# A change to a kernel

A Trainium2 kernel in Tile. Each change is traced through the code before it is run; then its result is given, and at the end why.

## The inputs

The reference program's inputs, by name, type and shape:

~~~text
L0_attn_x: float32 [16, 512, 128]
L0_attn_Wq: float32 [128, 128]
L0_attn_bq: float32 [128]
L0_attn_Wk: float32 [128, 128]
L0_attn_bk: float32 [128]
L0_attn_Wv: float32 [128, 128]
L0_attn_bv: float32 [128]
L0_attn_Wo: float32 [128, 128]
L0_attn_bo: float32 [128]
L0_ffn_gate_w: float32 [8, 128]
L0_ffn_w1: float32 [8, 512, 128]
L0_ffn_w2: float32 [8, 128, 512]
L0_ffn_w3: float32 [8, 512, 128]
~~~

## The kernel

This version passes the check below.

~~~python
import math
from contextlib import ExitStack
import concourse.bass as bass
import concourse.tile as tile
from concourse import mybir
from concourse._compat import with_exitstack
from concourse.masks import make_identity
F32 = mybir.dt.float32
F32R = mybir.dt.float32r
BF16 = mybir.dt.bfloat16
AF = mybir.ActivationFunctionType
ALU = mybir.AluOpType
AX = mybir.AxisListType
P = 128
NHEADS = 16
DK = 8
NG = 4
HR = 32
NPC = 3
HV = 32
GROUPS = (3, 4, 4, 3, 2)
SPG = max(GROUPS)
BIG = 3.0e38
LEAD = 21
LN_EPS = 1e-5
DEN_MIN = 1e-9
JITTER2 = 0.02
@with_exitstack
def post_ln_layer(
    ctx: ExitStack,
    tc: tile.TileContext,
    x: bass.AP,
    wqT: bass.AP,
    bq: bass.AP,
    wkT: bass.AP,
    bk: bass.AP,
    wvT: bass.AP,
    bv: bass.AP,
    woT: bass.AP,
    bo: bass.AP,
    gateT: bass.AP,
    w1T: bass.AP,
    w2T: bass.AP,
    w3T: bass.AP,
    out: bass.AP,
):
    nc = tc.nc
    B, L, D = x.shape
    E, F = w1T.shape[1], w1T.shape[2]
    NT = L // P
    NFC = F // P
    SCALE = 1.0 / math.sqrt(DK)
    assert D == P and L == 512 and NT == 4
    const = ctx.enter_context(tc.tile_pool(name="const", bufs=1))
    work = ctx.enter_context(tc.tile_pool(name="work", bufs=2))
    small = ctx.enter_context(tc.tile_pool(name="small", bufs=2))
    ps = ctx.enter_context(tc.tile_pool(name="ps", bufs=1, space=bass.MemoryType.PSUM))
    group = ctx.enter_context(tc.tile_pool(name="group", bufs=3))
    dram = ctx.enter_context(tc.tile_pool(name="dram", bufs=2, space=bass.MemoryType.DRAM))
    banks = ps.tile([P, 8, 512], F32, name="banks")
    SCORES, MAXIMA, HIDDEN, ELSE, AV = 0, 2, 4, 6, 7
    freed = {k: 0 for k in range(AV)}
    held = []
    shared = [True]
    dealt = [0]
    def age(*ks):
        return min(dealt[0] - freed[k] if k in freed else -1 for k in ks)
    def take(k):
        del freed[k]
        return k
    def release(*ks):
        for k in ks:
            assert k not in freed
            freed[k] = dealt[0]
    def take_pair(home):
        if shared[0] and (home != HIDDEN or AV in freed):
            home = max((SCORES, MAXIMA, HIDDEN), key=lambda k: age(k, k + 1))
        k = home
        return take(k), take(k + 1)
    def pair(ks):
        return banks[:, ks[0] : ks[1] + 1, :]
    def one(dtype=F32):
        def worth(k):
            return age(k, k ^ 1) - 800 if k < ELSE else min(age(k), 800)
        k = max((k for k in sorted(freed) if shared[0] or k >= ELSE), key=worth)
        held.append(take(k))
        bank = banks[:, k, :]
        return bank if dtype == F32 else bank.bitcast(dtype)
    def mm(out, lhsT, rhs, start=True, stop=True):
        nc.tensor.matmul(out, lhsT, rhs, start=start, stop=stop)
        dealt[0] += 2 * rhs.shape[-1]
    class Counted:
        ISSUE = 150
        walked = 0
        def __getattr__(self, name):
            op = getattr(nc.vector, name)
            def counted(*args, **kwargs):
                wide = max(a[:].free_size() for a in args if hasattr(a, "shape"))
                self.walked += wide * (7 if name == "reciprocal" else 1) + self.ISSUE
                return op(*args, **kwargs)
            return counted
    dve = Counted()
    def turned(out, src, identity):
        nc.tensor.transpose(out, src, identity)
        dealt[0] += P
    ident = const.tile([P, P], F32, name="ident")
    make_identity(nc, ident)
    xts = {}
    def load_x(b):
        xt = work.tile([P, NT, D], F32, tag="xt", name=f"xt{b}")
        nc.sync.dma_start(xt, x[b].rearrange("(p t) d -> p t d", t=NT))
        xts[b] = xt
    load_x(0)
    dense = const.tile([P, 4, D], F32, name="dense")
    for i, w in enumerate((wqT, wkT, wvT, woT)):
        nc.sync.dma_start(dense[:, i, :], w)
    gate = const.tile([P, E], F32, name="gate")
    nc.sync.dma_start(gate, gateT)
    bvb = const.tile([P, D], F32, name="bvb")
    nc.sync.dma_start(bvb, bv.partition_broadcast(P))
    bob = const.tile([P, D], F32, name="bob")
    nc.sync.dma_start(bob, bo.partition_broadcast(P))
    bqk = const.tile([P, 2], F32, name="bqk")
    for i, bias in enumerate((bq, bk)):
        nc.sync.dma_start(bqk[:, i : i + 1], bias.rearrange("(d o) -> d o", o=1))
    NOPS = 3
    qts, kts, mts = [], [], []
    for i in range(NOPS):
        qts.append(const.tile([P, 2, L], F32R, name=f"qt{i}"))
        kts.append(const.tile([P, 2, L], F32R, name=f"kt{i}"))
        mts.append(const.tile([P, 2, L], BF16, name=f"mt{i}"))
    ones_b = const.tile([P, P], BF16, name="ones_b")
    nc.gpsimd.memset(ones_b, 1.0)
    ident_b = const.tile([P, P], BF16, name="ident_b")
    dve.tensor_copy(ident_b, ident)
    keymask = const.tile([P, 1], F32, name="keymask")
    dve.memset(keymask, 1.0)
    dve.memset(keymask[0:1, :], 0.0)
    vaugs = []
    for i in range(2):
        va = const.tile([P, NT, NHEADS, HV], F32, name=f"vaug{i}")
        nc.gpsimd.memset(va, 0.0)
        nc.gpsimd.memset(va[:, :, :, 16:18], 2.0)
        dve.tensor_scalar(
            va[:, 0, :, 17:18], va[:, 0, :, 17:18], keymask, None, ALU.mult
        )
        vaugs.append(va)
    revidx = const.tile([P, E], F32, name="revidx")
    for e in range(E):
        dve.memset(revidx[:, e : e + 1], float(E - e))
    mhalf = const.tile([P, NT], F32, name="mhalf")
    dve.memset(mhalf, -0.5)
    WROW = 2 * F + NFC * D
    wcat = dram.tile([E * P, WROW], F32, name="wcat")
    def concat_weights(e, part):
        rows = wcat.rearrange("(e p) c -> p e c", p=P)
        w = (w1T, w3T, w2T.rearrange("p e c d -> p e (c d)"))[part]
        nc.sync.dma_start(rows[:, e, part * F : (part + 1) * F], w[:, e, :])
    def tiles_of(cap):
        return 2 * cap // P + E - 1
    CAP = SPG * L
    JT = CAP // P
    KT = tiles_of(CAP)
    ZW = 260
    before = const.tile([P, P], F32, name="before")
    nc.gpsimd.memset(before, 1.0)
    nc.gpsimd.affine_select(
        before, before, pattern=[[1, P]], compare_op=ALU.is_gt, fill=0.0, base=0,
        channel_multiplier=-1,
    )
    zeros = const.tile([P, ZW], F32, name="zeros")
    nc.gpsimd.memset(zeros, 0.0)
    ones = const.tile([P, P], F32, name="ones")
    nc.gpsimd.memset(ones, 1.0)
    ones8 = const.tile([P, E], F32, name="ones8")
    dve.memset(ones8, 1.0)
    zero8 = const.tile([P, E], F32, name="zero8")
    dve.memset(zero8, 0.0)
    edge = const.tile([P, JT], F32, name="edge")
    for j in range(JT):
        dve.memset(edge[:, j : j + 1], float(j * P))
    kidx = const.tile([P, KT], F32, name="kidx")
    for k in range(KT):
        dve.memset(kidx[:, k : k + 1], float(k))
    pidx_i = const.tile([P, 1], mybir.dt.int32, name="pidx_i")
    nc.gpsimd.iota(pidx_i, pattern=[[0, 1]], base=0, channel_multiplier=1)
    pidx = const.tile([P, 1], F32, name="pidx")
    dve.tensor_copy(pidx, pidx_i)
    def transposed(dst, src_tiles):
        for t, s in enumerate(src_tiles):
            turned(dst[:, t * P : (t + 1) * P], s, ident)
    XW = D + 2
    YROWS = SPG * NT * P * 2
    token = const.tile([P, SPG, NT], F32, name="token")
    dve.tensor_scalar_mul(token[:, 0, 0:1], pidx, float(2 * NT))
    for t in range(1, NT):
        dve.tensor_scalar_add(token[:, 0, t : t + 1], token[:, 0, 0:1], float(2 * t))
    for i in range(1, SPG):
        dve.tensor_scalar_add(token[:, i, :], token[:, 0, :], float(i * P * NT * 2))
    nobody = const.tile([P, KT], F32, name="nobody")
    dve.tensor_scalar(nobody, kidx, float(P), float(YROWS), ALU.mult, ALU.add)
    dve.tensor_scalar_add(nobody, nobody, pidx)
    def layernorm(dst, z, tag):
        st = small.tile([P, NT, 6], F32, tag="lnst", name=f"lnst{tag}")
        mv = small.tile([P, NT, 2], F32, tag="lnmv", name=f"lnmv{tag}")
        for t in range(NT):
            dve.bn_stats(st[:, t, :], z[:, t, :])
            yield MORE
        for t in range(NT):
            dve.bn_aggr(mv[:, t, :], st[:, t, :])
        rs = small.tile([P, NT], F32, tag="lnrs", name=f"lnrs{tag}")
        dve.tensor_scalar_add(rs, mv[:, :, 1], LN_EPS)
        nc.gpsimd.tensor_tensor(rs, rs, mhalf, ALU.pow)
        yield REST
        yield None
        off = small.tile([P, NT], F32, tag="lnoff", name=f"lnoff{tag}")
        dve.scalar_tensor_tensor(off, mv[:, :, 0], -1.0, rs, ALU.mult, ALU.mult)
        for t in range(NT):
            if t > 0:
                yield TURN
            nc.scalar.activation(
                dst[:, t, 0:D], z[:, t, :], AF.Identity, bias=off[:, t : t + 1],
                scale=rs[:, t : t + 1],
            )
    ONE = "one"
    PAIR = "pair"
    TURN = "turn"
    POOL = "pool"
    NOW = "now"
    REST = "rest"
    LONG = "long"
    MORE = "more"
    SCORE = 680
    qkrows, xTs, vas, xbs, nms, oTs = {}, {}, {}, {}, {}, {}
    def project(b):
        xt = xts[b]
        yield ONE
        pt = one()
        transposed(pt, [xt[:, t, :] for t in range(NT)])
        xT = work.tile([P, L], F32, tag="xT", name=f"xT{b}")
        nc.scalar.copy(xT, pt)
        xTs[b] = xT
        qkrows[b] = [
            dram.tile([NHEADS, HR, L], F32, tag=f"{n}row", name=f"{n}row{b}") for n in "qk"
        ]
        for i, rows in enumerate(qkrows[b]):
            yield ONE
            qk = one()
            mm(qk, dense[:, i, :], xT)
            hi = work.tile([P, L], F32R, tag=f"hi{i}", name=f"hi{i}_{b}", bufs=1)
            nc.scalar.activation(hi, qk, AF.Identity, bias=bqk[:, i : i + 1])
            lo = work.tile([P, L], F32R, tag=f"lo{i}", name=f"lo{i}_{b}", bufs=1)
            dve.scalar_tensor_tensor(
                lo, qk, bqk[:, i : i + 1], hi.bitcast(F32), ALU.add, ALU.subtract
            )
            for r, src in enumerate(((hi, lo, lo, hi), (hi, lo, hi, lo))[i]):
                nc.sync.dma_start(rows[:, DK * r : DK * r + DK, :], src.bitcast(F32))
    def values(b):
        yield ONE
        xt, xT = xts.pop(b), xTs.pop(b)
        xb = work.tile([P, NT, D], F32, tag="xb", name=f"xb{b}", bufs=3)
        nc.gpsimd.tensor_tensor(
            xb, xt, bob.unsqueeze(1).to_broadcast([P, NT, D]), ALU.add
        )
        va = vaugs[b % 2]
        for h in range(2):
            if h == 1:
                yield LONG
            pv, ts = one(), slice(2 * h, 2 * h + 2)
            for t in range(2):
                mm(
                    pv[:, t * D : (t + 1) * D], xT[:, (2 * h + t) * P : (2 * h + t + 1) * P],
                    dense[:, 2, :],
                )
            dve.tensor_tensor(
                va[:, ts, :, 0:DK],
                pv[:, 0 : 2 * D].rearrange("p (t h d) -> p t h d", t=2, d=DK),
                bvb.rearrange("p (h d) -> p h d", d=DK).unsqueeze(1).to_broadcast([P, 2, NHEADS, DK]),
                ALU.add,
            )
        nc.gpsimd.tensor_copy(va[:, 1:NT, :, DK : 2 * DK], va[:, 1:NT, :, 0:DK])
        nc.gpsimd.tensor_scalar(
            va[:, 0, :, DK : 2 * DK], va[:, 0, :, 0:DK], keymask, None, ALU.mult
        )
        xbs[b], vas[b] = xb, va
    def operands(b, half):
        return tuple(o[(2 * b + half) % NOPS] for o in (qts, kts, mts))
    def load_operands(b, half):
        for o, rows in zip(operands(b, half), qkrows[b]):
            nc.sync.dma_start(
                o.bitcast(F32),
                rows[8 * half : 8 * half + 8, :, :].rearrange("(s j) r l -> (j r) s l", j=4),
            )
    def maxima(b, n):
        half, s, t, m = n // 16, n // 8 % 2, n // 2 % 4, (n + LEAD + 1) % 2
        qt, kt, _ = operands(b, half)
        if n % 16 == 0:
            nms[b, half] = small.tile([P, NT, 2, 4], F32, tag="nm", name=f"nm{b}_{half}")
        ks = take_pair(MAXIMA)
        pm = pair(ks)
        for u in range(2):
            at = slice(HR * (2 * m + u), HR * (2 * m + u + 1))
            nc.tensor.matmul(
                pm[:, u, :], qt[at, s, t * P : (t + 1) * P], kt[at, s, :], start=True, stop=True
            )
        dealt[0] += SCORE // 2
        return ks, nms[b, half][:, t, s, 2 * m : 2 * m + 2]
    def reduce_maxima(ks, nm):
        dve.tensor_reduce(nm, pair(ks), AX.X, ALU.max, negate=True)
        release(*ks)
    def put_maxima(b, half):
        yield NOW
        nm = nms.pop((b, half)).rearrange("p t s j -> p t j s")
        pc = small.tile([P, NT, 4, NPC, 2], BF16, tag="pc", name=f"pc{b}_{half}")
        for r in range(NPC):
            nc.gpsimd.tensor_copy(pc[:, :, :, r, :], nm)
            if r < NPC - 1:
                rest = small.tile([P, NT, 4, 2], F32, tag="rest", name=f"rest{b}_{half}_{r}")
                nc.gpsimd.tensor_tensor(rest, nm, pc[:, :, :, r, :], ALU.subtract)
                nm = rest
        yield REST
        yield ONE
        n = 8 * NPC
        pm = one(BF16)
        for t in range(NT):
            turned(
                pm[0:n, t * P : (t + 1) * P],
                pc[:, t, :, :, :].rearrange("p j r s -> p (j r s)"), ident_b,
            )
        mT = work.tile([n, L], BF16, tag="mT", name=f"mT{b}_{half}", bufs=1)
        nc.scalar.copy(mT, pm[0:n, 0:L])
        mt = operands(b, half)[2]
        for j in range(4):
            nc.sync.dma_start(
                mt[HR * j : HR * j + NPC, :, :], mT[2 * NPC * j : 2 * NPC * (j + 1), :]
            )
    exs = {}
    def scores(b, n):
        g, c, m = n // 8, n // 2 % 4, n % 2
        qt, kt, mt = operands(b, g // 2)
        ks = take_pair(SCORES)
        pc = pair(ks)
        for first in (True, False):
            for u in range(2):
                at = HR * (2 * m + u)
                if first:
                    nc.tensor.matmul(
                        pc[:, u, :], ones_b[at : at + NPC, :], mt[at : at + NPC, g % 2, :],
                        start=True, stop=False,
                    )
                else:
                    nc.tensor.matmul(
                        pc[:, u, :], kt[at : at + HR, g % 2, c * P : (c + 1) * P],
                        qt[at : at + HR, g % 2, :], start=False, stop=True,
                    )
            if first:
                yield
        dealt[0] += SCORE // 2
        yield ks
    def exponentials(b, n, ks):
        ex = work.tile([P, 2, L], F32, tag="ex", name=f"ex{b}_{n}", bufs=4)
        nc.scalar.activation(ex, pair(ks), AF.Exp, scale=SCALE)
        release(*ks)
        exs[b, n] = ex
    def weighted(b, n):
        g, c = n // 8, n // 2 % 4
        av, ex = banks[:, AV, :], (exs.pop((b, n)), exs.pop((b, n + 1)))
        for j in range(4):
            nc.tensor.matmul(
                av[32 * j : 32 * j + 32, :], vas[b][:, c, 4 * g + j, :], ex[j // 2][:, j % 2, :],
                start=(c == 0), stop=(c == NT - 1),
            )
        dealt[0] += 2 * L
        if c == NT - 1:
            oT = work.tile([P, L], F32, tag="oT", name=f"oT{b}_{g}", bufs=5)
            nc.scalar.copy(oT, av)
            oTs[b, g] = oT
    def after_attention(b, grp):
        at = work.tile([P, NT, D], F32, tag="turned", name=f"at{b}")
        aw = work.tile([P, NT, NHEADS, 18], F32, tag="aw", name=f"aw{b}", bufs=1)
        for t in range(NT):
            yield ONE
            po = one()
            transposed(po, [oTs[b, g][:, t * P : (t + 1) * P] for g in range(NG)])
            nc.scalar.copy(aw[:, t, :, :], po.rearrange("p (h r) -> p h r", r=HV)[:, :, 0:18])
        yield None
        n = NT * NHEADS
        heads = aw.rearrange("p t h r -> p (t h) r")
        dve.scalar_tensor_tensor(
            heads[:, :, 17], heads[:, :, 16], DEN_MIN, heads[:, :, 17], ALU.mult, ALU.max
        )
        den = small.tile([P, n, 2], F32, tag="den", name=f"den{b}")
        for h in range(2):
            yield MORE
            some = slice(h * n // 2, (h + 1) * n // 2)
            dve.reciprocal(den[:, some, :], heads[:, some, 16:18])
        both = work.tile([P, n, 2, DK], F32, tag="wide", name=f"both{b}")
        for t in range(NT):
            some = slice(t * NHEADS, (t + 1) * NHEADS)
            (dve if tail[0] else nc.gpsimd).tensor_tensor(
                both[:, some, :, :],
                heads[:, some, 0:16].rearrange("p h (s d) -> p h s d", d=DK),
                den[:, some, :].unsqueeze(3).to_broadcast([P, NHEADS, 2, DK]),
                ALU.mult,
            )
            nc.gpsimd.tensor_tensor(
                at[:, t, :].rearrange("p (h d) -> p h d", d=DK), both[:, some, 0, :],
                both[:, some, 1, :], ALU.add,
            )
        for _ in range(2 if tail[0] else 4):
            yield REST
        yield ONE
        pa = one()
        transposed(pa, [at[:, t, :] for t in range(NT)])
        aT = work.tile([P, L], F32, tag="turned", name=f"aT{b}")
        nc.scalar.copy(aT, pa)
        z = work.tile([P, NT, D], F32, tag="z", name=f"z{b}", bufs=4)
        xb = xbs.pop(b)
        for h in range(2):
            yield LONG
            pa, ts = one(), slice(2 * h, 2 * h + 2)
            for t in range(2):
                mm(
                    pa[:, t * D : (t + 1) * D], aT[:, (2 * h + t) * P : (2 * h + t + 1) * P],
                    dense[:, 3, :],
                )
            dve.tensor_tensor(
                z[:, ts, :], pa[:, 0 : 2 * D].rearrange("p (t d) -> p t d", d=D), xb[:, ts, :], ALU.add
            )
        yield None
        x1 = work.tile([P, NT, XW], F32, tag="x1", name=f"x1_{b}")
        nc.gpsimd.tensor_copy(x1[:, :, D], token[:, b - grp.first, :])
        yield from layernorm(x1, z, f"a{b}")
        nc.scalar.dma_start(
            grp.x1[b - grp.first].rearrange("p (t d) -> p t d", d=D), x1[:, :, 0:D]
        )
        yield ONE
        px = one()
        transposed(px, [x1[:, t, 0:D] for t in range(NT)])
        x1T = work.tile([P, L], F32, tag="turned", name=f"x1T{b}")
        nc.scalar.copy(x1T, px)
        yield from route(b, x1, x1T, grp)
        if b == grp.first + grp.size - 1:
            yield None
            yield from plan(grp)
            ready.append(grp)
    class Group:
        def __init__(self, g):
            self.g, self.size, self.first = g, GROUPS[g], sum(GROUPS[:g])
            self.cap = self.size * L
            self.tiles = tiles_of(self.cap)
            self.puts = f"puts{g}"
            self.gets = f"gets{g}"
            self.xg = xgs[g % 2][0 : E * self.cap, :]
            self.yd = dram.tile([YROWS + tiles_of(CAP) * P, D], F32, tag="yd", name=f"yd{g}")
            self.x1 = dram.tile([SPG, P, NT * D], F32, tag="x1d", name=f"x1d{g}", bufs=3)
            self.wts = group.tile([P, SPG, 2, NT], F32, tag="wts", name=f"wts{g}")
            self.count = zero8
            self.at = {}
            self.last = False
    xgs = []
    for i in range(2):
        xgs.append(dram.tile([E * CAP, XW], F32, name=f"xg{i}", bufs=1))
    CLEARS = 32
    def clear(i, part):
        rows = E * CAP // CLEARS
        wide = rows * XW // P
        nc.sync.dma_start(
            xgs[i][part * rows : (part + 1) * rows, :]
            .rearrange("(p r) d -> p (r d)", p=P).rearrange("p (n c) -> p n c", c=ZW),
            zeros.unsqueeze(1).to_broadcast([P, wide // ZW, ZW]),
        )
    def route(b, x1, x1T, grp):
        i = b - grp.first
        quick = i == grp.size - 1
        eng = dve if quick else nc.gpsimd
        yield ONE
        pg = one()
        for t in range(NT):
            mm(pg[:, t * E : (t + 1) * E], x1T[:, t * P : (t + 1) * P], gate)
        lg = small.tile([P, 2, NT, E], F32, tag="lg", name=f"lg{b}")
        nc.scalar.copy(lg[:, 0, :, :], pg[:, 0 : NT * E].rearrange("p (t e) -> p t e", e=E))
        mx = small.tile([P, 2, NT], F32, tag="mx", name=f"mx{b}")
        oh = small.tile([P, 2, NT, E], F32, tag="oh", name=f"oh{b}")
        ix = small.tile([P, 2, NT], F32, tag="ix", name=f"ix{b}")
        wide = [P, NT, E]
        for s in range(2):
            yield None
            if s == 1:
                dve.scalar_tensor_tensor(
                    lg[:, 1, :, :], oh[:, 0, :, :], -BIG, lg[:, 0, :, :], ALU.mult, ALU.add
                )
            dve.tensor_reduce(mx[:, s, :], lg[:, s, :, :], AX.X, ALU.max)
            yield MORE
            eq = small.tile(wide, F32, tag="eq", name=f"eq{b}_{s}")
            dve.tensor_tensor(
                eq, lg[:, s, :, :], mx[:, s, :].unsqueeze(2).to_broadcast(wide), ALU.is_equal
            )
            dve.tensor_tensor(eq, eq, revidx.unsqueeze(1).to_broadcast(wide), ALU.mult)
            yield MORE
            dve.tensor_reduce(ix[:, s, :], eq, AX.X, ALU.max)
            dve.tensor_tensor(
                oh[:, s, :, :], eq, ix[:, s, :].unsqueeze(2).to_broadcast(wide), ALU.is_equal
            )
        yield None
        nc.gpsimd.tensor_copy(x1[:, :, D + 1], ix[:, 0, :])
        ab = small.tile(wide, F32, tag="ab", name=f"ab{b}")
        dve.scalar_tensor_tensor(
            ab, lg[:, 0, :, :], -1.0, lg[:, 0, :, :], ALU.mult, ALU.max
        )
        fac = small.tile([P, 2, NT, E], F32, tag="fac", name=f"fac{b}")
        for s in range(2):
            dve.tensor_tensor(
                fac[:, s, :, :], ab, mx[:, s, :].unsqueeze(2).to_broadcast(wide), ALU.max
            )
        yield None
        dif = small.tile([P, 2 * NT, E], F32, tag="dif", name=f"dif{b}")
        dve.tensor_tensor(
            dif,
            mx.rearrange("p s t -> p (s t)").unsqueeze(2).to_broadcast([P, 2 * NT, E]),
            lg.rearrange("p s t e -> p (s t) e"),
            ALU.subtract,
        )
        keep = small.tile([P, 2 * NT, E], F32, tag="keep", name=f"keep{b}")
        dve.scalar_tensor_tensor(
            keep, fac.rearrange("p s t e -> p (s t) e"), JITTER2, dif, ALU.mult, ALU.is_ge
        )
        ez = small.tile([P, 2 * NT, E], F32, tag="ez", name=f"ez{b}")
        nc.scalar.activation(ez, dif, AF.Exp, scale=-1.0)
        yield None
        dve.tensor_tensor(ez, ez, keep, ALU.mult)
        sm = small.tile([P, 2 * NT], F32, tag="sm", name=f"sm{b}")
        dve.tensor_reduce(sm, ez, AX.X, ALU.add)
        dve.reciprocal(sm, sm)
        yield MORE
        dve.scalar_tensor_tensor(
            ez, oh.rearrange("p s t e -> p (s t) e"), 0.5,
            sm.unsqueeze(2).to_broadcast([P, 2 * NT, E]), ALU.mult, ALU.mult,
        )
        dve.tensor_reduce(
            grp.wts[:, i, :, :], ez.rearrange("p (s t) e -> p s t e", s=2), AX.X, ALU.add
        )
        sel = small.tile(wide, F32, tag="sel", name=f"sel{b}")
        eng.tensor_tensor(sel, oh[:, 0, :, :], oh[:, 1, :, :], ALU.add)
        yield ONE
        flat = sel.rearrange("p t e -> p (t e)")
        n = NT * E
        pk = one()
        mm(pk[:, 0:n], before, flat)
        mm(pk[:, n : 2 * n], ones, flat)
        pre = small.tile([P, 2, NT, E], F32, tag="pre", name=f"pre{b}")
        nc.scalar.copy(pre, pk[:, 0 : 2 * n].rearrange("p (s t e) -> p s t e", s=2, e=E))
        yield None
        rank = small.tile([P, NT + 1, E], F32, tag="rank", name=f"rank{b}")
        eng.tensor_copy(rank[:, 0, :], grp.count)
        for t in range(NT):
            if t % 2 == 1 and quick:
                yield MORE
            eng.tensor_tensor(
                rank[:, t + 1, :], rank[:, t, :], pre[:, 1, t, :], ALU.add
            )
        grp.count = rank[:, NT, :]
        full = small.tile(wide, F32, tag="full", name=f"full{b}")
        eng.tensor_tensor(
            full, rank[:, 0:NT, :], pre[:, 0, :, :], ALU.add
        )
        if quick:
            yield None
        own = small.tile([P, 2, NT, E], F32, tag="own", name=f"own{b}")
        for s in range(2):
            eng.tensor_tensor(own[:, s, :, :], oh[:, s, :, :], full, ALU.mult)
        if quick:
            yield MORE
        else:
            yield REST
            yield REST
            yield None
        rk = small.tile([P, 2, NT], F32, tag="rk", name=f"rk{b}")
        dve.tensor_reduce(rk, own, AX.X, ALU.add)
        slot = small.tile([P, 2, NT], F32, tag="slot", name=f"slot{b}")
        dve.tensor_scalar(
            slot, ix, -float(grp.cap), float(E * grp.cap), ALU.mult, ALU.add
        )
        sloti = small.tile([P, 2, NT], mybir.dt.int32, tag="sloti", name=f"sloti{b}")
        dve.tensor_tensor(sloti, slot, rk, ALU.add)
        for t in range(NT):
            for s in range(2):
                yield POOL
                put = nc.gpsimd.indirect_dma_start(
                    out=grp.xg, out_offset=bass.IndirectOffsetOnAxis(ap=sloti[:, s, t : t + 1], axis=0),
                    in_=x1[:, t, :], in_offset=None,
                    bounds_check=E * grp.cap - 1, oob_is_err=True,
                )
                tc.declare_no_dep(put.ins, group=grp.puts, reason="rows of different tokens")
                tc.add_to_no_dep_group(grp.puts, put.ins)
    def plan(grp):
        g, I32 = grp.g, mybir.dt.int32
        JT, KT = grp.cap // P, grp.tiles
        full = small.tile([P, E, JT], F32, tag="pl_full", name=f"pl_full{g}")
        dve.tensor_tensor(
            full, grp.count.unsqueeze(2).to_broadcast([P, E, JT]),
            edge[:, 0:JT].unsqueeze(1).to_broadcast([P, E, JT]), ALU.is_gt,
        )
        num = small.tile([P, E], F32, tag="pl_num", name=f"pl_num{g}")
        dve.tensor_reduce(num, full, AX.X, ALU.add)
        end = small.tile([P, E], F32, tag="pl_end", name=f"pl_end{g}")
        dve.tensor_tensor_scan(end, ones8, num, 0.0, ALU.mult, ALU.add)
        yield None
        past = small.tile([P, KT, E], F32, tag="pl_past", name=f"pl_past{g}")
        wide = [P, KT, E]
        dve.tensor_tensor(
            past, kidx[:, 0:KT].unsqueeze(2).to_broadcast(wide), end.unsqueeze(1).to_broadcast(wide), ALU.is_ge
        )
        ek = small.tile([P, KT], F32, tag="pl_ek", name=f"pl_ek{g}")
        dve.tensor_reduce(ek, past, AX.X, ALU.add)
        step = small.tile([P, E], F32, tag="pl_step", name=f"pl_step{g}")
        dve.tensor_scalar_mul(step, grp.count, -1.0)
        dve.tensor_tensor(step[:, 0 : E - 1], step[:, 0 : E - 1], grp.count[:, 1:E], ALU.add)
        steps = small.tile([P, KT, E], F32, tag="pl_steps", name=f"pl_steps{g}", bufs=1)
        dve.tensor_tensor(steps, past, step.unsqueeze(1).to_broadcast(wide), ALU.mult)
        own = small.tile([P, KT], F32, tag="pl_own", name=f"pl_own{g}")
        dve.tensor_reduce(own, steps, AX.X, ALU.add)
        yield None
        dve.tensor_tensor(past, past, num.unsqueeze(1).to_broadcast(wide), ALU.mult)
        jk = small.tile([P, KT], F32, tag="pl_jk", name=f"pl_jk{g}")
        dve.tensor_reduce(jk, past, AX.X, ALU.add)
        dve.tensor_tensor(jk, kidx[:, 0:KT], jk, ALU.subtract)
        dve.tensor_scalar_min(ek, ek, float(E - 1))
        dve.tensor_scalar_min(jk, jk, float(JT - 1))
        yield None
        grp.rows = group.tile([P, 2 * KT], I32, tag="rows", name=f"rows{g}")
        rows = grp.rows.rearrange("p (k s) -> p k s", s=2)
        dve.tensor_scalar_mul(rows[:, :, 0], ek, float(P))
        dve.tensor_scalar_mul(jk, jk, float(P))
        dve.scalar_tensor_tensor(rows[:, :, 1], ek, float(grp.cap), jk, ALU.mult, ALU.add)
        dve.tensor_scalar_add(jk, jk, pidx)
        grp.mark = group.tile([P, 3, KT], F32, tag="mark", name=f"mark{g}")
        dve.tensor_scalar(grp.mark[:, 0, :], ek, -1.0, float(E), ALU.mult, ALU.add)
        dve.scalar_tensor_tensor(
            grp.mark[:, 1, :], own, grp.count[:, 0:1], jk, ALU.add, ALU.is_gt
        )
        dve.tensor_tensor(grp.mark[:, 2, :], grp.mark[:, 1, :], nobody[:, 0:KT], ALU.mult)
        dve.tensor_tensor(grp.mark[:, 2, :], nobody[:, 0:KT], grp.mark[:, 2, :], ALU.subtract)
    FETCHES = 4
    def rows_of(grp, k):
        if k % FETCHES == 0:
            why = "plan() clamps both"
            n = min(2 * FETCHES, 2 * (grp.tiles - k))
            _, at = nc.values_load_multi_w_load_instructions(
                grp.rows[0:1, 2 * k : 2 * k + n], engines=[mybir.EngineType.SP], min_val=0,
                max_val=E * CAP, skip_runtime_bounds_check_because=why,
            )
            grp.at[k // FETCHES] = [
                nc.s_assert_within(
                    r, 0, (E * grp.cap - P) if i % 2 else (E - 1) * P,
                    skip_runtime_bounds_check_because=why,
                )
                for i, r in enumerate(at)
            ]
        return grp.at[k // FETCHES][k % FETCHES * 2 : k % FETCHES * 2 + 2]
    def fetch_tokens(grp, k):
        xs = work.tile([P, XW], F32, tag="xs", name=f"xs{grp.g}_{k}", bufs=7)
        nc.sync.dma_start(xs, grp.xg[bass.ds(rows_of(grp, k)[1], P), :])
        return xs
    def fetch_weights(grp, k):
        ws = work.tile([P, WROW], F32, tag="ws", name=f"ws{grp.g}_{k}", bufs=7)
        at = grp.at[k // FETCHES][k % FETCHES * 2]
        nc.sync.dma_start(ws, wcat[bass.ds(at, P), :])
        return ws
    def experts(grp):
        g, KT = grp.g, grp.tiles
        wss, xss, xsTs, hTs, tos, puts = {}, {}, {}, {}, {}, []
        def up(k, s, ks):
            for c in range(NFC):
                if c == NFC // 2:
                    yield None
                f = s * F + c * P
                mm(banks[:, ks[s], c * P : (c + 1) * P], wss[k][:, f : f + P], xsTs[k])
        def activate(k, ks):
            th = work.tile([P, 512], F32, tag="th", name=f"th{g}_{k}", bufs=2)
            nc.scalar.activation(th, banks[:, ks[0], :], AF.Tanh, scale=0.5)
            hT = work.tile([P, 512], F32, tag="hT", name=f"hT{g}_{k}", bufs=3)
            def before():
                dve.scalar_tensor_tensor(th, th, 1.0, banks[:, ks[0], :], ALU.add, ALU.mult)
                release(ks[0])
            def beside():
                dve.tensor_tensor(hT, th, banks[:, ks[1], :], ALU.mult)
                release(ks[1])
                hTs[k] = hT
            late.append(before)
            return beside
        def down_and_turn(j, k):
            pt = one()
            yx = work.tile([P, 2, D], F32, tag="yx", name=f"yx{g}_{k}", bufs=4)
            lo, hi = 0 if j >= 0 else 1, 2 if k < KT else 1
            if k < KT:
                xs = xss.pop(k)
                turned(pt[:, D : 2 * D], xs[:, 0:D], ident)
                xsTs[k] = yx[:, 1, :]
                to = small.tile([P, 1], F32, tag="to", name=f"to{g}_{k}", bufs=6)
                mark = grp.mark[:, :, k : k + 1]
                nc.gpsimd.tensor_scalar(
                    to, xs[:, D + 1 : D + 2], mark[:, 0, :], xs[:, D : D + 1],
                    ALU.is_equal, ALU.add,
                )
                tos[k] = small.tile([P, 1], mybir.dt.int32, tag="toi", name=f"toi{g}_{k}", bufs=8)
                nc.gpsimd.tensor_scalar(
                    tos[k], to, mark[:, 1, :], mark[:, 2, :], ALU.mult, ALU.add
                )
            if j >= 0:
                while j not in hTs:
                    late.pop(0)()
                ws, hT = wss.pop(j), hTs.pop(j)
                for c in range(NFC):
                    mm(
                        pt[:, 0:D], hT[:, c * P : (c + 1) * P],
                        ws[:, 2 * F + c * D : 2 * F + (c + 1) * D],
                        start=(c == 0), stop=(c == NFC - 1),
                    )
            nc.scalar.copy(
                yx[:, lo:hi, :], pt[:, lo * D : hi * D].rearrange("p (s d) -> p s d", d=D)
            )
            if j >= 0:
                puts.append((yx, tos.pop(j)))
        def put_results():
            yx, to = puts.pop(0)
            put = nc.gpsimd.indirect_dma_start(
                out=grp.yd, out_offset=bass.IndirectOffsetOnAxis(ap=to, axis=0),
                in_=yx[:, 0, :], in_offset=None,
                bounds_check=YROWS + tiles_of(CAP) * P - 1, oob_is_err=True,
            )
            tc.declare_no_dep(put.ins, group=grp.gets, reason="rows of different slots")
            tc.add_to_no_dep_group(grp.gets, put.ins)
        for _ in range(0 if tail[0] else DELAY):
            yield TURN
        for k in range(TOKENS):
            xss[k] = fetch_tokens(grp, k)
            if k < AHEAD:
                wss[k] = fetch_weights(grp, k)
            if not tail[0]:
                yield TURN
        for k in range(2):
            yield ONE
            down_and_turn(-1, k)
        for k in range(KT + 2):
            grp.last = k >= KT - 2
            if k < KT:
                yield PAIR
                ks = take_pair(HIDDEN)
                yield from up(k, 0, ks)
                beside = activate(k, ks)
            if k > 1 or k + 2 < KT:
                yield ONE
                while puts:
                    put_results()
                down_and_turn(k - 2, k + 2)
            if k < KT:
                yield None
                yield from up(k, 1, ks)
                late.append(beside)
                if k + TOKENS < KT:
                    xss[k + TOKENS] = fetch_tokens(grp, k + TOKENS)
                if k + AHEAD < KT:
                    wss[k + AHEAD] = fetch_weights(grp, k + AHEAD)
        put_results()
    def finish(grp, i):
        b = grp.first + i
        n = P * NT * 2
        for _ in range(spare[0]):
            yield REST
        yt = work.tile([P, NT, 2, D], F32, tag="wide", name=f"yt{b}")
        nc.sync.dma_start(
            yt, grp.yd[i * n : (i + 1) * n, :].rearrange("(p t s) d -> p t s d", t=NT, s=2)
        )
        z = work.tile([P, NT, D], F32, tag="z", name=f"z2_{b}", bufs=4)
        nc.sync.dma_start(z.rearrange("p t d -> p (t d)"), grp.x1[i])
        for _ in range(spare[0]):
            yield REST
        yield None
        for t in range(NT):
            if not tail[0]:
                for s in range(2):
                    w = grp.wts[:, i, 1 - s, t : t + 1]
                    nc.gpsimd.tensor_scalar(yt[:, t, s, :], yt[:, t, s, :], w, None, ALU.mult)
                for s in range(2):
                    nc.gpsimd.tensor_tensor(z[:, t, :], yt[:, t, s, :], z[:, t, :], ALU.add)
                yield REST
                continue
            w = grp.wts[:, i, :, t : t + 1]
            dve.scalar_tensor_tensor(
                z[:, t, :], yt[:, t, 1, :], w[:, 0, :], z[:, t, :], ALU.mult, ALU.add
            )
            dve.scalar_tensor_tensor(
                z[:, t, :], yt[:, t, 0, :], w[:, 1, :], z[:, t, :], ALU.mult, ALU.add
            )
            yield MORE
        if not tail[0]:
            yield REST
            yield None
        yield from layernorm(z, z, f"f{b}")
        nc.scalar.dma_start(out[b].rearrange("(p t) d -> p t d", t=NT), z)
    ready, finishing, late = [], [], []
    tail = [False]
    spare = [3]
    UNITS = 32
    ROOM = 350
    PATIENCE = 3
    DELAY = 2
    AHEAD = 3
    TOKENS = 5
    PAUSE = 2400
    CHAIN = 58
    BASE = 1450
    TILE = 12 * 2 * P + P
    grps, active, begun, finals, running = {}, [], {}, [], []
    class Steps:
        def __init__(self, gen, urgent=False):
            self.gen, self.urgent, self.last = gen, urgent, None
            self.more()
        def of(self, grp):
            self.grp, self.left = grp, grp.tiles * TILE
            after = grp.first + grp.size + (GROUPS[grp.g + 1] if grp.g + 1 < len(GROUPS) else 0)
            self.until = UNITS * after + CHAIN + 5
            return self
        def more(self):
            self.need, self.rested = next(self.gen, "end"), dealt[0] + PAUSE
            while held:
                release(held.pop())
            return self.need != "end"
    def start(turn, gen):
        begun.setdefault(turn, []).append(gen)
    def call(f, *args):
        yield REST
        f(*args)
    for b in range(B):
        at = UNITS * b
        if b > 0:
            start(at - UNITS + 2, call(load_operands, b, 0))
            start(at - UNITS + 17, call(load_operands, b, 1))
            start(at - UNITS + 3, values(b))
        if b > 1:
            start(at - 2 * UNITS + 8, call(load_x, b))
            start(at - 2 * UNITS + 22, project(b))
    start(-LEAD + 1, call(load_x, 1))
    start(-LEAD + 4, project(1))
    start(-LEAD + 8, values(0))
    for part in range(CLEARS):
        start(-8 + part, call(clear, 0, part))
        start(2 * UNITS + 24 + part, call(clear, 1, part))
    for e in range(E):
        for part in range(3):
            start(UNITS + 4 + 6 * e + 2 * part, call(concat_weights, e, part))
    def everything():
        for gen in (project(0),):
            gen = Steps(gen)
            while gen.more():
                pass
        for half in range(2):
            load_operands(0, half)
        turn, last_final, carry, served = -LEAD, -UNITS, 0, dve.walked
        before_turn = dealt[0]
        end = UNITS * B
        while turn < end + 2 or active or running or finishing or ready or late:
            b, n = divmod(turn, UNITS)
            now, ahead = 0 <= turn < end, turn + LEAD < end
            if turn == end + 2:
                release(AV)
            turn_takes = max(2000, (dealt[0] - before_turn) * 4 // 5 + 500)
            served = min(served + turn_takes, dve.walked)
            before_turn = dealt[0]
            tail[0] = turn >= end
            shared[0] = turn >= end + 2 or all(gen.need == TURN for gen in running)
            if now:
                unit = scores(b, n)
                next(unit)
            if ahead:
                pm = maxima(*divmod(turn + LEAD, UNITS))
            if now:
                exponentials(b, n, next(unit))
            if n % 2 == 1 and 1 < turn <= end + 1:
                weighted(*divmod(turn - 3, UNITS))
            if ahead:
                reduce_maxima(*pm)
                if (turn + LEAD) % 16 == 15:
                    gen = put_maxima((turn + LEAD) // UNITS, (turn + LEAD) % UNITS // 16)
                    active.insert(0, Steps(gen))
            while late:
                late.pop(0)()
            active.extend(Steps(gen) for gen in begun.pop(turn, []))
            if n == 2 and 0 < b <= B:
                g = next(g for g in range(len(GROUPS)) if b <= sum(GROUPS[: g + 1]))
                if g not in grps:
                    grps[g] = Group(g)
                active.append(Steps(after_attention(b - 1, grps[g]), urgent=b == sum(GROUPS[: g + 1])))
            if finishing and (turn - last_final >= UNITS - 10 or turn >= end):
                if sum(gen in active for gen in finals) < (2 if turn >= end else 1):
                    finals.append(Steps(finishing.pop(0)))
                    active.append(finals[-1])
                    last_final = turn
            if ready and all(gen.grp.last for gen in running) and len(running) < 2:
                grp = ready.pop(0)
                running.append(Steps(experts(grp)).of(grp))
            busy = now and n % 2 == 1
            gen = next((
                gen for gen in active if gen.need == ONE
                or gen.need == LONG and (not busy or gen.last is None or turn - gen.last > 1)
            ), None)
            order = [gen] if gen else []
            order += [gen for gen in active if gen.need not in (ONE, LONG)]
            put = False
            for gen in order:
                if gen.need == POOL and put:
                    continue
                if gen.need == REST and turn >= end and running and dealt[0] < gen.rested:
                    continue
                if gen.last is None:
                    gen.last = turn
                for _ in range(3):
                    free = dve.walked - served < turn_takes - ROOM or turn >= end
                    late_by = turn - gen.last - (1 if gen.urgent else PATIENCE)
                    if not (gen.need in (ONE, LONG, NOW, POOL, REST, TURN) or free or late_by > 0):
                        break
                    put = put or gen.need == POOL
                    gen.last = turn
                    gen.more()
                    if gen.need != MORE:
                        break
                if gen.need == "end":
                    active.remove(gen)
            for gen in list(active):
                if tail[0] and gen.urgent and gen.need in (POOL, TURN, None) and not gen.more():
                    active.remove(gen)
            for gen in running:
                if gen.need == TURN:
                    gen.more()
            if running:
                gen = running[0]
                goal = gen.left / max(gen.until - turn, 1)
                if turn >= end:
                    goal = TILE // 2
                    spare[0] = 1 if gen.grp.g < len(GROUPS) - 1 or finishing else 0
                elif turn < end:
                    goal += BASE
                carry += goal
            else:
                carry = 0
            while running and dealt[0] - before_turn < carry:
                gen, at = running[0], dealt[0]
                if gen.need == TURN:
                    break
                if gen.need == PAIR and (not shared[0] or len(freed) < 6):
                    while late:
                        late.pop(0)()
                if not gen.more():
                    running.pop(0)
                    finishing.extend(finish(gen.grp, i) for i in range(gen.grp.size))
                gen.left -= dealt[0] - at
            carry = max(-600, min(600, carry - dealt[0] + before_turn))
            turn += 1
    with tc.manual_schedule(
        engines={
            mybir.EngineType.PE, mybir.EngineType.DVE, mybir.EngineType.Activation,
            mybir.EngineType.Pool, mybir.EngineType.SP,
        }
    ):
        everything()
def kernel(**inputs):
    import numpy as np
    import concourse.bacc as bacc
    from concourse.bass_utils import run_bass_kernel_spmd
    def lay(a, *perm):
        a = np.asarray(a)
        return np.ascontiguousarray(a.transpose(perm) if perm else a)
    g = {k: np.asarray(v) for k, v in inputs.items()}
    E, F, D = g["L0_ffn_w1"].shape
    laid = {
        "x": lay(g["L0_attn_x"]),
        "wqT": lay(g["L0_attn_Wq"], 1, 0), "bq": lay(g["L0_attn_bq"]),
        "wkT": lay(g["L0_attn_Wk"], 1, 0), "bk": lay(g["L0_attn_bk"]),
        "wvT": lay(g["L0_attn_Wv"], 1, 0), "bv": lay(g["L0_attn_bv"]),
        "woT": lay(g["L0_attn_Wo"], 1, 0), "bo": lay(g["L0_attn_bo"]),
        "gateT": lay(g["L0_ffn_gate_w"], 1, 0),
        "w1T": lay(g["L0_ffn_w1"], 2, 0, 1),
        "w2T": lay(g["L0_ffn_w2"].reshape(E, D, F // P, P), 3, 0, 2, 1),
        "w3T": lay(g["L0_ffn_w3"], 2, 0, 1),
    }
    nc = bacc.Bacc("TRN2", target_bir_lowering=False, num_devices=1)
    arrays, args = {}, []
    for name, a in laid.items():
        arrays[f"in_{name}"] = a
        args.append(
            nc.dram_tensor(f"in_{name}", a.shape, mybir.dt.from_np(a.dtype), kind="ExternalInput").ap()
        )
    args.append(nc.dram_tensor("out_0", laid["x"].shape, F32, kind="ExternalOutput").ap())
    with tile.TileContext(nc) as tc:
        post_ln_layer(tc, *args)
    r = run_bass_kernel_spmd(nc, [arrays], core_ids=[0])
    return r.results[0]["out_0"]
~~~

## The check

Each version is built for the chip and then run in the instruction-level simulator with its race detector on. The run must end, and the outputs must be finite and agree with the reference within bounds. A version can fail by a data race, a semaphore race, a deadlock, NaN or inf, wrong values, a read of memory that it has not written, or a refusal by the build. The simulator fills memory that was never written with NaN and refuses most reads of bytes that still belong to an earlier tile. Tile gives a tile its slot at its first write; tiles of one tag take their slots in the order in which the code first writes them, while other ready work may be reordered; a deadlock over slots is found when the kernel is built. The race detector takes semaphore waits and drains, with what follows from them, as order. Queue order serves between TensorE's matmuls and transposes, except in the row-tile case below; on another engine it does not order a compute instruction's write after an earlier compute instruction's read, whatever the distance. It also counts as data races, when nothing orders them, two engines on one PSUM bank and 32-partition quadrant, reads included; two matmuls from different row tiles of one tiling mode into one bank and quadrant; and two Pool instructions in which different Q7 cores both read or both write the same 16 partitions, the cores being counted from each operand's start partition. A wait on an engine's compute instruction covers its earlier compute instructions. Most reads of SBUF or PSUM bytes last written under another tensor's name are refused, padding included.

## Change 1, to the kernel above

~~~diff
--- before.py
+++ after.py
@@ -313,12 +313,13 @@
         nm = nms.pop((b, half)).rearrange("p t s j -> p t j s")
         pc = small.tile([P, NT, 4, NPC, 2], BF16, tag="pc", name=f"pc{b}_{half}")
         for r in range(NPC):
-            nc.gpsimd.tensor_copy(pc[:, :, :, r, :], nm)
+            dve.tensor_copy(pc[:, :, :, r, :], nm)
+            if r == 1:
+                yield NOW
             if r < NPC - 1:
                 rest = small.tile([P, NT, 4, 2], F32, tag="rest", name=f"rest{b}_{half}_{r}")
-                nc.gpsimd.tensor_tensor(rest, nm, pc[:, :, :, r, :], ALU.subtract)
+                dve.tensor_tensor(rest, nm, pc[:, :, :, r, :], ALU.subtract)
                 nm = rest
-        yield REST
         yield ONE
         n = 8 * NPC
         pm = one(BF16)
@@ -541,7 +542,7 @@
             grp.wts[:, i, :, :], ez.rearrange("p (s t) e -> p s t e", s=2), AX.X, ALU.add
         )
         sel = small.tile(wide, F32, tag="sel", name=f"sel{b}")
-        eng.tensor_tensor(sel, oh[:, 0, :, :], oh[:, 1, :, :], ALU.add)
+        dve.tensor_tensor(sel, oh[:, 0, :, :], oh[:, 1, :, :], ALU.add)
         yield ONE
         flat = sel.rearrange("p t e -> p (t e)")
         n = NT * E
@@ -810,6 +811,7 @@
     TOKENS = 5
     PAUSE = 2400
     CHAIN = 58
+    FILL = 12
     BASE = 1450
     TILE = 12 * 2 * P + P
     grps, active, begun, finals, running = {}, [], {}, [], []
@@ -820,7 +822,7 @@
         def of(self, grp):
             self.grp, self.left = grp, grp.tiles * TILE
             after = grp.first + grp.size + (GROUPS[grp.g + 1] if grp.g + 1 < len(GROUPS) else 0)
-            self.until = UNITS * after + CHAIN + 5
+            self.until = UNITS * after + CHAIN + FILL
             return self
         def more(self):
             self.need, self.rested = next(self.gen, "end"), dealt[0] + PAUSE
@@ -858,7 +860,7 @@
         for half in range(2):
             load_operands(0, half)
         turn, last_final, carry, served = -LEAD, -UNITS, 0, dve.walked
-        before_turn = dealt[0]
+        before_turn, owed = dealt[0], False
         end = UNITS * B
         while turn < end + 2 or active or running or finishing or ready or late:
             b, n = divmod(turn, UNITS)
@@ -893,7 +895,7 @@
                     grps[g] = Group(g)
                 active.append(Steps(after_attention(b - 1, grps[g]), urgent=b == sum(GROUPS[: g + 1])))
             if finishing and (turn - last_final >= UNITS - 10 or turn >= end):
-                if sum(gen in active for gen in finals) < (2 if turn >= end else 1):
+                if sum(gen in active for gen in finals) < (2 if turn >= end + 16 else 1):
                     finals.append(Steps(finishing.pop(0)))
                     active.append(finals[-1])
                     last_final = turn
@@ -905,6 +907,9 @@
                 gen for gen in active if gen.need == ONE
                 or gen.need == LONG and (not busy or gen.last is None or turn - gen.last > 1)
             ), None)
+            if owed:
+                gen = None
+            taken = gen is not None and now
             order = [gen] if gen else []
             order += [gen for gen in active if gen.need not in (ONE, LONG)]
             put = False
@@ -948,6 +953,9 @@
                 gen, at = running[0], dealt[0]
                 if gen.need == TURN:
                     break
+                owed = gen.need == ONE and taken
+                if owed:
+                    break
                 if gen.need == PAIR and (not shared[0] or len(freed) < 6):
                     while late:
                         late.pop(0)()
@@ -955,7 +963,7 @@
                     running.pop(0)
                     finishing.extend(finish(gen.grp, i) for i in range(gen.grp.size))
                 gen.left -= dealt[0] - at
-            carry = max(-600, min(600, carry - dealt[0] + before_turn))
+            carry = max(-600, min(1200, carry - dealt[0] + before_turn))
             turn += 1
     with tc.manual_schedule(
         engines={
~~~

### Trace

1. The hunks in order.
   - `put_maxima`: three copies into `pc` and two subtractions into `rest` go from Pool to VectorE; a `yield NOW` comes after the r=1 copy and the `yield REST` before `ONE` goes. Tags `pc`, `rest` (2 slots each).
   - `route`: `sel` is always written by `dve`.
   - `FILL = 12` replaces 5 in `self.until`.
   - `owed` starts False.
   - Two finals at once only from `end + 16`, formerly from `end`.
   - `if owed: gen = None`, and `taken`.
   - The running loop breaks when its need is `ONE` and `taken`.
   - The upper clamp of `carry` goes from 600 to 1200.

2. Are the moved operands legal? `pc[:, :, :, r, :]` has free dims [24,4],[6,4],[1,2]; `nm` has [8,4],[1,4],[4,2]. That is a partition dim plus three, within the 4-D operand the Trainium skill describes. All start at partition 0 in SBUF, so no two inputs start in different quadrants. VectorE computes in fp32 and may mix fp32 with bf16. `Counted` calls `a[:].free_size()` on these APs, as it does on `mx.rearrange(...)` elsewhere. The values are those of the Pool version.

3. Who orders the moved instructions? On VectorE the r=0 subtraction reads what the copy just wrote, and the skill warns that the pipeline drain does not make that safe. Tile emits the semaphores for such dependences, and no `declare_no_dep` covers these instructions. `pc` is written fully before the transposes: r=0 and r=1 before the `NOW`, r=2 after it and before `ONE`. `sel` is read by `mm(pk..., flat)` after its write. Closed.

4. Is `mt` still loaded before `scores` reads it? The tile is const, so a late load would mean stale maxima. `put_maxima` starts when (turn+21)%16==15, e.g. turn -6 relative to its half.
   - Turn -6: body up to `NOW`. Turn -5: the rest up to `ONE`. Turn -4: the transposes.
   - Before: turn -6 up to `REST`, turn -5 to `ONE`, turn -4 transposes. The same count.
   - Scores come at turn 0, leaving three spare turns, and the generator sits at index 0 of `active`.

5. Can `owed` block for long? It is set inside the while loop with `running[0].need == ONE`. Next turn `gen` is None, so `taken` is False; on loop entry `owed` becomes False and the `ONE` proceeds. The loop is entered if dealt work is below `carry`. After the break `carry` is positive, and `goal` adds over 1450. An even turn has dealt about 680, so it enters. An odd turn has 680+1024=1704 and may be missed when `left` is nearly 0, but the following even turn enters. `running[0]` cannot be removed while owed, so the flag cannot stick. At turn >= 512 `taken` is False. Turn -4 is even: at most one loss there, so transposes by -3 or -2.

6. Do other `ONE` chains miss their deadlines? `project(b)` starts at n=22 and `load_operands(b, 0)` reads `qkrows` at n=2 of the next block: about 12 turns for three `ONE` steps. Competing are one `put_maxima` and two or three steps of `after_attention`/`route`. Running takes a `ONE` once per tile, 12·256+128=3200 dealt, at perhaps 600 to 1250 a turn, so owed costs about one turn in three or four. Six or so remain for three. The `oT` slots (5): the four transposes at n=2..5 must precede the second `oT` of the next block, at n=17. Room enough.

7. Does the later `until` break reuse across groups? Group ends move 7 turns: g0 near 294, g1 near 352+70=422, g2 near 518.
   - `xg0`: the last `fetch_tokens` of g0 is about six tiles before its end, near 265; block 7 starts `after_attention` at 258 and its puts come some 35 or 40 turns on, near 295. For g1/g3: about 400 against 425. For g2/g4: about 504 against 513 or later.
   - `yd`, should its tiles reuse bytes: `yd3` is first written after g2's end, past 515; `finish(g1, 3)` loads near 490. `yd4` comes near 575; g2's finals load by about 550.
   - `x1d`, should its tiles reuse bytes: `x1d4` comes three groups after `x1d1`.

8. `x1d` by hand. A final started at T loads `yt` and `z` at T+2 and ends near T+18, plus waits for `free`. Starts are 22 apart: g1 gives 422, 444, 466, 488; last load 490. Block 14: `ONE` at 482..485, denominators 486, four `REST`, `ONE` 491, `LONG` 493 and 494, layernorm 495..501, so `x1d4` is written near 501 or later. Eleven turns remain. Finals would need to stretch to about 26 turns each to cross. VectorE work is roughly 2030 a turn against `turn_takes` of about 2150, so `free` mostly holds; this is an estimate, not a proof. `wts4` is written after 510, `wts1` last read near 498.

9. Does the tail limit upset `wide` (2 slots)? `both15` is written and fully read in one step near turn 519, before 528. With one final until 528, at most one `yt` is live then, so a slot is free. Later two finals hold two `yt` and no `both` follows. The change narrows this hazard.

10. Does the clamp of 1200 upset `th` (2) or `hT` (3)? A third `activate` in one turn needs a third `PAIR`; with two pairs pending `len(freed)` is at most 4, so `late` is flushed first. Unshared, every `PAIR` flushes. `down_and_turn` also pops `late` until `hTs` has j. Bank 6 taken twice in a turn is released after each `more()`, and Tile orders its users by bank.

11. Weighing: no certain fault appears. The write of `x1d4` comes after the last load of `x1d1` with about eleven turns to spare, by these estimates. The forecast is a pass.

Verdict before the run: it passes the check (chance of passing: 77 in 100).

### Result

The version passed the check.

## Why change 1 passed

A near version deadlocked:

~~~text
DeadlockException: Deadlock detected!
Tile both15_14206 (needed by I-14207, InstTensorTensor from kernel.py::100) is waiting for a slot of tag 'wide' of pool 'work' (bufs=2); all of that tag's slots are held by yt7_14152, yt8_14169.
Tile th3_4_14337 (needed by I-14338, InstActivation from kernel.py::682) is waiting for a slot of tag 'th' of pool 'work' (bufs=2); all of that tag's slots are held by th3_2_14200, th3_3_14256.
Tile xs3_11_14482 (needed by I-14483, InstDMACopy from kernel.py::664) is waiting for a slot of tag 'xs' of pool 'work' (bufs=7); all of that tag's slots are held by xs3_10_14439, xs3_4_14024, xs3_5_14130, xs3_6_14184, xs3_7_14248, xs3_8_14312, xs3_9_14376.
[cut]
~~~

From that version to this one:

~~~diff
--- before.py
+++ after.py
@@ -896,5 +896,5 @@
                 active.append(Steps(after_attention(b - 1, grps[g]), urgent=b == sum(GROUPS[: g + 1])))
             if finishing and (turn - last_final >= UNITS - 10 or turn >= end):
-                if sum(gen in active for gen in finals) < (2 if turn >= end else 1):
+                if sum(gen in active for gen in finals) < (2 if turn >= end + 16 else 1):
                     finals.append(Steps(finishing.pop(0)))
                     active.append(finals[-1])
~~~

The riskiest place is tag `wide`. `both` and `yt` share it in pool `work`, with `bufs=2`. `both15` is first written late, about turn 518 (`end` is 512), by VectorE because `tail[0]` is then true. The readers of `yt` in `finish` are VectorE instructions too in the tail.

In the near version the bound became 2 at `end`. The message shows the result: `both15` needs a slot and `yt7`, `yt8` hold both. Likely their readers stand behind the `both15` write on VectorE, which `tc.manual_schedule` keeps in code order, so the slot could never be freed. The `th3_4` and `xs3_11` waits are likely consequences of the stalled VectorE queue.

Here `(2 if turn >= end + 16 else 1)` allows one final, hence one live `yt`, until turn 528. `both15` takes the other slot, and the step that writes it also issues its last reader, the Pool add into `at`. Block 15 is the last, so two `yt` may hold both slots afterwards.

The deciding rule comes from the check and the message: a slot goes to a tile at its first write, and code order fixes who gets it.

The near run ended in the build, so no program reached a chip.

The trace in hindsight. The forecast was right. Step 9 decided it: one `yt` beside `both15` before 528, and "no both follows"; the near version's message names that tag. Step 11 singles out `x1d4` after `x1d1`, while the only failure shown was in `wide`. Steps 6, 7 and 8 rest on estimated turns: the cost of `owed`, the group ends near 294, 422 and 518, the eleven spare turns. The pass settles for the build and simulator that `x1d`, `yd`, `oT` and `th` neither deadlock nor race; the actual margins are not run.

To carry over. When a change alters how many generators may be open at once under a manual schedule, count the live tiles of each shared tag at each first write of the other tile in that tag, and where they fill its `bufs` check that no access of the holders has to wait behind that first write, by code order on its engine or through another engine.
